# A change to a kernel

A Trainium2 kernel in raw Bass. Each change is traced through the code before it is run; then its result is given, and at the end why.

## The inputs

From the reference program:

~~~python
kernel_name = 'mk_pixart_resid_d1_seqx_r8_8ba66b'
~~~

The reference program's inputs, by name, type and shape:

~~~text
x: float32 [128, 64, 128]
cond_1024: float32 [128, 128]
ctx_1024: float32 [128, 64, 128]
L0_xcond_attn1_wq: float32 [128, 1024]
L0_xcond_attn1_wk: float32 [128, 1024]
L0_xcond_attn1_wv: float32 [128, 1024]
L0_xcond_attn1_wo: float32 [1024, 128]
L0_xcond_attn1_bo: float32 [128]
L0_xcond_attn2_wq: float32 [128, 1024]
L0_xcond_attn2_wk: float32 [128, 1024]
L0_xcond_attn2_wv: float32 [128, 1024]
L0_xcond_attn2_wo: float32 [1024, 128]
L0_xcond_attn2_bo: float32 [128]
L0_xcond_ff_w1: float32 [128, 1024]
L0_xcond_ff_b1: float32 [1024]
L0_xcond_ff_w2: float32 [512, 128]
L0_xcond_ff_b2: float32 [128]
L0_xcond_norm1_w: float32 [128, 256]
L0_xcond_norm1_b: float32 [256]
L0_xcond_norm2_w: float32 [128, 256]
L0_xcond_norm2_b: float32 [256]
L0_xcond_norm3_w: float32 [128, 256]
L0_xcond_norm3_b: float32 [256]
L0_ffn_wqkv: float32 [24, 128]
L0_ffn_w1: float32 [8, 704, 128]
L0_ffn_w2: float32 [8, 128, 352]
~~~

## The kernel

This version passes the check below. Parts that the changes do not touch are left out, as marked.

~~~python
from contextlib import ExitStack
from itertools import count
import concourse.bass as bass
from concourse import mybir
F32 = mybir.dt.float32
F32R = mybir.dt.float32r
U32 = mybir.dt.uint32
ALU = mybir.AluOpType
ACT = mybir.ActivationFunctionType
AX_X = mybir.AxisListType.X
P = 128
EPS = 1e-5
def pixart_block_moe(nc, t_in, out):
    x_d, cond_d, ctx_d = t_in["x"], t_in["cond_1024"], t_in["ctx_1024"]
    B, S, D = x_d.shape
    assert D == P and ctx_d.shape[1] == S == 64
    INNER = t_in["L0_xcond_attn1_wq"].shape[1]
    DH = 64
    H = INNER // DH
    HG = 8
    HH = HG // 2
    DFF = t_in["L0_xcond_ff_w2"].shape[0]
    FT = DFF // P
    E, F2, _ = t_in["L0_ffn_w1"].shape
    F = F2 // 2
    CT = 512
    NT = CT // P
    NC = B * S // CT
    SCALE = float(DH) ** -0.5
    UNITS = 2 * H // HG
# ... lines 31 to 43 left out
    REG = [(b - a) * CT + P for a, b in GROUPS]
# ... lines 45 to 49 left out
    WS = 2 * F + 3 * P
# ... lines 51 to 54 left out
    with ctx:
        def sem(name):
            return ctx.enter_context(nc.semaphore(name))
# ... lines 58 to 89 left out
        cum = sb("cum", [P, E])
        rowtab = sb("rowtab", [1, TILES], mybir.dt.int32)
        wtab = sb("wtab", [1, TILES], mybir.dt.int32)
        rows = sb("rows", [P, 2, NT, RW])
        RAWS = 4
        raw_1 = sb("raw_1", [P, RAWS, 6, P])
        raw_2 = sb("raw_2", [P, RAWS, F])
        TMX = TB * BODIES[0]
        tb_hr = sb("tb_hr", [P, 2 * TMX * E])
        tb2 = tb_hr[0:1].rearrange("p (k n e) -> p k n e", k=2, e=E)
        hr = tb_hr[:, 0:CT]
        tb3 = sb("tb3", [1, 4, TMX])
        n1 = CT * (GROUPS[0][1] - GROUPS[0][0]) // P
        tb1 = tb_hr[0:1, 0:E * n1].rearrange("p (e n) -> p e n", e=E)
# ... lines 104 to 115 stand in the diff
            WR = sa("WR", [P, 3 * E])
            b_o = sa("b_o", [P, 2, D])
            b_1 = sa("b_1", [P, 2 * FT])
            b_2 = sa("b_2", [P, 1])
            with ExitStack() as working:
                def sw(name, shape, dt=F32):
                    return sb(name, shape, dt, working)
                kp = sw("kp", [P, HG, CT])
                vp = sw("vp", [P, 2 * NT, CT])
                pr = sw("pr", [P, NT, CT])
# ... lines 126 to 132 stand in the diff
                tmp = sw("tmp", [P, NT, D])
                res = sw("res", [P, NT, D])
                y1r = sw("y1r", [P, NT, D])
                y2r = sw("y2r", [P, NT, D])
                gl = sw("gl", [P, 2, CT], F32R)
                oT = sw("oT", [P, CT])
                htm = sw("htm", [P, NT, D])
                st = sw("st", [P, NT, 6])
                lv = [sw(f"lv{k}", [P, 8 if k else 12, NT]) for k in range(4)]
                rt_o = sw("rt_o", [P, NT, E])
                mx = sw("mx", [P, 2, HG])
                sm = sw("sm", [P, NT, HG])
            with ExitStack() as staging:
                def sg(name, shape, dt=F32):
                    return sb(name, shape, dt, staging)
                raw, rawo = [], []
                for a in range(2):
                    raw.append([sg(f"raw{a}{k}", [P, INNER]) for k in range(3)])
                    rawo.append(sg(f"rawo{a}", [P, H // 2, D]))
                raw1 = sg("raw1", [P, 2 * DFF])
                raw2 = sg("raw2", [P, FT, D])
                rawr = sg("rawr", [3 * E, D])
                wT = [[sg(f"wT{a}{k}", [P, H // 2, P]) for k in range(3)] for a in range(2)]
                rawn = sg("rawn", [P, 3, 2 * D])
                brow = sg("brow", [1, 3, 2 * D])
                rawc = sg("rawc", [B, D])
                condT = sg("condT", [P, B])
                emb = sg("emb", [B, 3, 2 * D])
                ones = sg("ones", [1, P])
        with ExitStack() as phase_b:
# ... lines 163 to 169 stand in the diff
            wt = sbb("wt", [P, 2, 2 * F])
            wd = sbb("wd", [P, 2, 3 * P])
            ux = sbb("ux", [P, 2, 3 * P])
            yo = sbb("yo", [P, TB, D])
            tg = sbb("tg", [P, TB], U32)
            cb = [[sbb(f"cb{q}{k}", [P, NT * D]) for k in range(3)] for q in range(4)]
        psum = [ctx.enter_context(nc.psum_tensor(f"ps{i}", [P, CT], F32)) for i in range(8)]
        psS, psM, psT, psF, psO = psum[0:2], psum[2], psum[3:6], psum[6], psum[7]
        RINGS = ([psS[0], *psT, psF, psS[1]], [psS[0], *psT, psF, psS[1]], [psF, *psT], [psT[2], psT[0], psT[1]])
        FIRST_KEYS = [psum[5], psum[6], psum[3]]
        consts, identity = sem("consts"), sem("identity")
        ld_w = [sem(f"ld_w{a}") for a in range(2)]
        ld_m, ld_n = sem("ld_m"), sem("ld_n")
        ld_b = sem("ld_b")
        su_pe, su_act, su_dve = sem("su_pe"), sem("su_act"), sem("su_dve")
        emb_w = sem("emb_w")
        ld_x, ld_c, ld_xa, ld_xn, ld_y1 = sem("ld_x"), sem("ld_c"), sem("ld_xa"), sem("ld_xn"), sem("ld_y1")
        ld_mod = [sem(f"ld_mod{n}") for n in range(3)]
# ... lines 188 to 194 stand in the diff
        backf = sem("backf")
        y1_done, y2_done, u_done, x1_done = sem("y1_done"), sem("y2_done"), sem("u_done"), sem("x1_done")
        stat = [sem(f"stat{k}") for k in range(4)]
        rstd = [sem(f"rstd{k}") for k in range(4)]
        nrm = [sem(f"nrm{k}") for k in range(4)]
        mods = [sem(f"mods{k}") for k in range(3)]
# ... lines 201 to 207 stand in the diff
        rt_qk, rt_peak, rt_sub, rt_exp = sem("rt_qk"), sem("rt_peak"), sem("rt_sub"), sem("rt_exp")
        rt_tot, rt_mul, rt_rec, rt_done = sem("rt_tot"), sem("rt_mul"), sem("rt_rec"), sem("rt_done")
        st_x1, st_xn, st_y1 = sem("st_x1"), sem("st_xn"), sem("st_y1")
        ld_u, st_u = sem("ld_u"), sem("st_u")
        made, rk, rx = sem("made"), sem("rk"), sem("rx")
        rt_ge, rt_idx, rt_gate, rt_id = sem("rt_ge"), sem("rt_idx"), sem("rt_gate"), sem("rt_id")
        rw_cp, pl_done, pl_out = sem("rw_cp"), sem("pl_done"), sem("pl_out")
        st_rows, st_pad = sem("st_rows"), sem("st_pad")
        DM = 16 * NG
        tb, tb_pad, tb_done = sem("tb"), sem("tb_pad"), sem("tb_done")
        ld_e = [sem(f"ld_e{r}") for r in range(RAWS)]
        eu_pe, eu_act, wa_cp, wg_cp, wd_cp = sem("eu_pe"), sem("eu_act"), sem("wa_cp"), sem("wg_cp"), sem("wd_cp")
        xl = [sem(f"xl{r}") for r in range(TB)]
        xt_pe, xt_cp, tg_cp = sem("xt_pe"), sem("xt_cp"), sem("tg_cp")
# ... lines 222 to 229 left out
        def mm3(ps, w, m, first=True, last=True, add=False):
            for n, (i, j) in enumerate([(1, 0), (0, 1), (0, 0)]):
                mm = nc.tensor.matmul(ps, w(i), m(j), start=(first and n == 0), stop=(last and n == 2))
            return mm
        def f32(ap):
            return ap.bitcast(F32)
# ... lines 236 to 241 left out
        def attention_tiles(a):
            return ([("T", a, k, g) for k in range(3) for g in range(H // 8)]
                    + [("M", a, g) for g in range(H // 4)] + [("V", a, g) for g in range(H // 4)])
        tiles += attention_tiles(0)
        N1 = len(tiles)
        NV = N1 - H // 4
        tiles += attention_tiles(1) + [("E", 1), ("E", 2), ("R",)]
# ... lines 249 to 255 left out
        places = [(NC + 1, 0, HG)] * 2 + [(i, u, h) for i in (NC + 1, NC + 2) for u in range(4) for h in range(HG + 1) if (i, u) != (NC + 1, 0)]
# ... lines 257 to 262 left out
        def ln_bank(c, k):
            return psO if first(c) and k == 0 else psM
# ... lines 265 to 273 left out
        def glu_buffers(c, f):
            if c_last(c) and f % 2:
                return htm[:].rearrange("p t d -> p (t d)"), cT[:]
# ... lines 277 to 287 left out
        def after(i, u):
            return (i, u + 1) if u < 3 else (i + 1, 0)
# ... lines 290 to 294 left out
            return 4 * i - 2 + u
        def rounds(engine, body):
            for i in range(4):
                body(i)
            with engine.Fori(4, NC - 1) as i:
                body(i)
            for i in range(NC - 1, NC + 3):
                body(i)
        def k_count(i, u, h):
            return HG * seq(i, u) + h + 1
        EARLY = 2
        def v_count(i, u, s):
            return 2 * NT * seq(i, u) + s + 1
        def products(i, u):
            return ([("v", s) for s in range(2 * NT)] if live(i, u) else []) + ([("k", h) for h in range(HG)] if live(*after(i, u)) else [])
# ... lines 310 to 319 stand in the diff
                  ((None, 3, "place", pl_out),))
        def place_at(c):
            return (1, 2) if isinstance(c, int) and c > NC - 3 else (4, 5)
        def misc_free(i, u):
            return [(done, i - lag + 1) for _, lag, _, done in STAGES[u] if ok(i - lag)]
        parts, room = [], 0
        for n in (3 * E, E * E, E, E, E):
            parts.append(oT[:, room:room + NT * n].rearrange("p (t n) -> p t n", t=NT))
            room += NT * n
        assert room <= CT
        mixed, qk4, rt_max, rt_sum, rt_dot = parts
        qk4 = qk4.rearrange("p t (a b) -> p t a b", a=E)
        def x1_free(c):
            return [(glu_lo, FT * (c + 1))]
        def gate_free(c):
            return [(st_x1, 16 * c), (nrm[3], c)] if not first(c) else []
        @block.sync
        def _(sp):
# ... lines 338 to 341 left out
            def store_emb(lo, hi):
                last = t_of[("E", hi - 1)]
                sp.wait_ge(su_act, last + 1)
                sp.wait_ge(su_dve, last + 1)
                sp.dma_start(emb_s[:, lo * 2 * D:hi * 2 * D], emb[:, lo:hi, :].rearrange("p n k -> p (n k)")).then_inc(emb_w, 16)
# ... lines 347 to 379 left out
            def load_experts(lo, hi):
                for e in range(lo, hi):
# ... lines 382 to 393 left out
            def load_some(lo, hi):
                for n in range(lo, hi):
# ... lines 396 to 421 left out
            def round_(i):
# ... lines 423 to 462 left out
                if ok(i):
                    if not first(i):
                        sp.wait_ge(cx, i)
# ... lines 466 to 542 left out
        def _(pe):
            pe.wait_ge(consts, 3)
            pe.wait_ge(identity, 2)
            def setup(lo, hi):
                for n, tile in enumerate(tiles):
                    if lo <= n < hi:
                        setup_tile(n, tile)
            def setup_tile(n, tile):
                ps = setup_bank(n)
                if n >= 4:
                    pe.wait_ge(su_dve, n - 3)
                if tile[0] == "T":
                    _, a, k, g = tile
                    pe.wait_ge(ld_w[a], 64)
                    for i in range(4):
                        mm = nc.tensor.transpose(ps[:, i * P:(i + 1) * P], raw[a][k][:, (4 * g + i) * P:(4 * g + i + 1) * P], ident[:])
                elif tile[0] in "MV":
                    kind, a, g = tile
                    pe.wait_ge(su_dve, t_of[("T", a, 2, 1)] + 1)
                    for i in range(4):
                        h = 8 * (g // 2) + 2 * i + g % 2
                        lo = 64 * (h % 2)
                        w = wT[a][1 if kind == "M" else 2][lo:lo + 64, h // 2, :]
                        m = wT[a][0][lo:lo + 64, h // 2, :] if kind == "M" else rawo[a][lo:lo + 64, h // 2, :]
                        mm = nc.tensor.matmul(ps[:, i * P:(i + 1) * P], w, m, start=True, stop=True)
                elif tile[0] == "R":
                    pe.wait_ge(ld_m, 112)
                    mm = nc.tensor.transpose(ps[:, 0:3 * E], rawr[:], ident[0:3 * E, 0:3 * E])
                elif tile[0] == "C":
                    pe.wait_ge(ld_n, 48)
                    mm = nc.tensor.transpose(ps[:, 0:B], rawc[:], ident[:])
                else:
                    pe.wait_ge(su_dve, t_of[("C",)] + 1)
                    if tile[1]:
                        pe.wait_ge(ld_m, 112)
                    nc.tensor.matmul(ps[:, 0:2 * D], condT[:], rawn[:, tile[1], :], start=True, stop=False)
                    mm = nc.tensor.matmul(ps[:, 0:2 * D], ones[:], brow[:, tile[1], :], start=False, stop=True)
                mm.then_inc(su_pe, 1)
            def wait(w):
                pe.wait_ge(*w)
            def keys(i, u, h, bank):
                a, g = divmod(u, 2)
                if a == 0:
# ... lines 586 to 602 stand in the diff
                    pe.wait_ge(kp_done, k_count(i, u, HG - 1))
                    if u == 2:
                        pe.wait_ge(hx_hi[1], i)
                if not (isinstance(n, int) and n < 2):
                    pe.wait_ge(sub_done, n - 1)
                for s in range(2):
                    cols = slice(p * P + 64 * s, p * P + 64 * s + 64)
                    mm = nc.tensor.matmul(psS[p % 2][64 * s:64 * s + 64, :].rearrange("p (h k) -> p h k", h=HG),
                                          hf[u // 2][:, cols], kp[:, :, cols], start=True, stop=True)
                mm.then_inc(s_done, 1)
            def turn(i, u, p):
                n = 4 * seq(i, u) + p
                for w in left_in(i, u, psT[p]) if p < 3 else [(pt_done, n - 2)]:
                    wait(w)
                pe.wait_ge(prob_done, n + 1)
                for k in range(4):
                    mm = nc.tensor.transpose(psT[p % 3][:, k * P:(k + 1) * P], pr[:, p, k * P:(k + 1) * P], ident[:])
                mm.then_inc(T_done, 1)
            def weigh(i, u, p):
                n = 4 * seq(i, u) + p
                a, g = divmod(u, 2)
                if p == 0 and u == 0 and ok(i - 2):
                    pe.wait_ge(y2_done, i - 1)
# ... lines 626 to 632 stand in the diff
                                              vp[:, 2 * p + s, m * D:(m + 1) * D], start=(g == 0 and p == 0 and m == 0), stop=(g == 1 and p == NT - 1 and m == 3))
                if g == 1 and p == NT - 1:
                    mm.then_inc(o_done[a], 1)
            def turn4(bank, done, src):
                for k in range(4):
                    mm = nc.tensor.transpose(bank[:, k * P:(k + 1) * P], src(k), ident[:])
                mm.then_inc(done, 1)
            def back(c, ready, done):
                pe.wait_ge(ready, c + 1)
                turn4(psM, done, lambda k: oT[:, k * P:(k + 1) * P])
            def ln_turn(c, k):
                pe.wait_ge(*((nrm[3], c + 1) if k == 3 else (mods[k], 2 * c + 2)))
                turn4(psM, hx[k], lambda t: rows[:, 0, t, 0:D] if k == 3 else (h1 if k == 0 else htm)[:, t, :])
            def glu_up(c, f):
                n = FT * c + f
# ... lines 648 to 654 left out
                for bank, col in zip(glu_banks(c, f), (f * P, DFF + f * P)):
                    mm = mm3(bank[:], lambda k: W1[:, k, col:col + P], lambda k: h3[:, k, :])
                mm.then_inc(ff_done, 1)
            def glu_down(c, f):
                pe.wait_ge(glu_lo, FT * c + f + 1)
                mm3(psF[:], lambda k: W2[:, k, f, :], lambda k: glu_buffers(c, f)[1][:, k, :], first=f == 0, last=f == FT - 1).then_inc(f2_done, 1)
            def router(c):
                for t in range(NT):
                    mm = nc.tensor.matmul(psM[:, t * 3 * E:(t + 1) * 3 * E], hr[:, t * P:(t + 1) * P], WR[:], start=True, stop=True)
                mm.then_inc(rm_done, 1)
            def place(c):
                bank = psM
                pe.wait_ge(rk, RS * c + 16)
                counted = isinstance(c, int) and c in (GROUPS[0][1], NC - 1)
                if counted:
                    pe.wait_ge(rx, 3)
                    sums = [tot[:]] if c == GROUPS[0][1] else [mc[:, NT - 1, :], ms[:, NT - 1, :]]
                    for k, m in enumerate(sums):
                        nc.tensor.matmul(bank[:, NT * E:NT * E + E], allone[:], m, start=k == 0, stop=k == len(sums) - 1)
                nc.tensor.matmul(bank[:, 0:NT * E], tri[:], ms[:].rearrange("p t e -> p (t e)"), start=True, stop=False)
                nc.tensor.matmul(bank[:, 0:NT * E], allone[:], mc[:].rearrange("p t e -> p (t e)"), start=False, stop=True).then_inc(pl_done, 1)
# ... lines 676 to 680 left out
            def expert_turn(e):
                r = e % RAWS
                if e == 0:
                    pe.wait_ge(sub_done, 4 * seq(NC - 1, 3) + 4)
                    pe.wait_ge(glu, FT * (NC - 2))
                pe.wait_ge(ld_e[r], 48 * (e // RAWS + 1))
                bank = expert_bank(e, 0)
                for j in range(4):
                    mm = nc.tensor.transpose(bank[:, j * P:(j + 1) * P], raw_1[:, r, j, :], ident[:])
                mm.then_inc(eu_pe, 1)
                bank = expert_bank(e, 1)
                nc.tensor.transpose(bank[:, 0:P], raw_1[:, r, 4, :], ident[:])
                nc.tensor.transpose(bank[:, P:P + 64], raw_1[0:64, r, 5, :], ident[0:64, 0:64])
                mm = nc.tensor.transpose(bank[:, P + 64:2 * P + 64], raw_2[:, r, 0:P], ident[:])
                mm.then_inc(eu_pe, 1)
                bank = expert_bank(e, 2)
                nc.tensor.transpose(bank[:, 0:P], raw_2[:, r, P:2 * P], ident[:])
                mm = nc.tensor.transpose(bank[0:F - 2 * P, P:2 * P], raw_2[:, r, 2 * P:F], ident[:])
                mm.then_inc(eu_pe, 1)
# ... lines 700 to 705 left out
            def up(n, r):
                b = r % 2
                used = None if isinstance(n, int) and n < 2 else n - 2
                if isinstance(n, int) and n - GLU_TILE in (0, 1):
                    pe.wait_ge(glu, FT * NC - 1 + n - GLU_TILE)
# ... lines 711 to 719 left out
            def half_up(bank, r, at):
                for k, w in FK:
                    mm = nc.tensor.matmul(bank[0:w, k * P:(k + 1) * P], wt[:, r % 2, at + k * P:at + k * P + w], xT[:, r % 2, :], start=True, stop=True)
                mm.then_inc(up_pe, 1)
            def down(n, r):
# ... lines 725 to 728 left out
                for k, w in FK:
                    mm = nc.tensor.matmul(bY[:, 0:D], ux[0:w, r % 2, k * P:(k + 1) * P], wd[0:w, r % 2, k * P:(k + 1) * P],
                                          start=k == 0, stop=k == 2)
                mm.then_inc(y_pe, 1)
# ... lines 733 to 749 left out
            def slot(i, u):
                here, last, then = live(i, u), live(*before(i, u)), live(*after(i, u))
# ... lines 752 to 755 left out
                if u == 0 and ok(i - 3) and not c_last(i - 3):
                    glu_down(i - 3, FT - 1)
                if here:
                    if u == 3 and ok(i - 2):
                        pe.wait_ge(glu, FT * (i - 2) + 1)
                    if u == 0 and ok(i - 3):
                        pe.wait_ge(glu, FT * (i - 2))
                    scores(i, u, 0)
                for p in range(NT):
                    if here and p < NT - 1:
                        scores(i, u, p + 1)
                    if last:
                        weigh(li, lu, p)
                def product(kind, x):
                    made, banks = products(i, u), RINGS[u]
# ... lines 771 to 777 stand in the diff
                        pe.wait_ge(sub_done, 4 * seq(i, u) + 3 + psS.index(bank))
                    elif bank in psS and isinstance(i, int) and i == NC:
                        pe.wait_ge(eu_act, 3 * E)
                    elif bank is psF and u < 2 and ok(i - 3):
                        pe.wait_ge(f2_out, i - 2)
                    if kind == "v":
                        values(i, u, x, bank)
                    else:
                        keys(*after(i, u), x, bank)
                if here:
                    for s in range(2 * NT):
                        product("v", s)
                def misc(lag, stage, evacuated=None):
                    if ok(i - lag):
                        for w in misc_free(i, u)[:evacuated] if evacuated else misc_free(li, lu):
                            wait(w)
                        stage(i - lag)
                def turn_context(c):
                    pe.wait_ge(ld_c, 16 * (c + 1))
                    turn4(psM, cx, lambda k: c_in[:, k, :])
# ... lines 798 to 804 left out
                for h in range(HG):
# ... lines 806 to 820 left out
                    if u == 2 and h == 3 and ok(i - 2) and not c_last(i - 2):
                        if here:
# ... lines 823 to 825 left out
                    if at_glu(i, u, h):
                        pe.wait_ge(hx_lo[2], NC)
                        pe.wait_ge(f2_out, NC - 1)
                        for f in range(FT):
                            glu_up(NC - 1, f)
                        for f in range(FT - 2):
                            glu_down(NC - 1, f)
                    if glu_here and h in (1, 3, 5):
                        if here and h == 1:
# ... lines 835 to 838 left out
                    if u == 3 and ok(i - 3) and h == place_at(i - 3)[0]:
                        for w in misc_free(li, lu):
                            wait(w)
                        place(i - 3)
                    fill(i, u, h)
                    if at_glu(i, u, h):
                        for f in range(FT - 2, FT):
                            glu_down(NC - 1, f)
                fill(i, u, HG)
# ... lines 848 to 852 left out
            for h in range(HG):
                if h == 2:
                    pe.wait_ge(su_dve, N1)
                if h >= len(FIRST_KEYS):
                    pe.wait_ge(kp_done, h + 1 - len(FIRST_KEYS))
# ... lines 858 to 865 left out
        def _(act):
            def copy(o, i):
                return nc.scalar.activation(o, i, ACT.Copy)
            def setup(lo, hi):
                for n, tile in enumerate(tiles):
                    if lo <= n < hi:
                        setup_copy(n, tile)
            def setup_copy(n, tile):
                ps = setup_bank(n)
                act.wait_ge(su_pe, n + 1)
                if tile[0] == "T":
                    _, a, k, g = tile
                    op = copy(wT[a][k][:, 4 * g:4 * g + 2, :].rearrange("p a b -> p (a b)"), ps[:, 0:2 * P])
                elif tile[0] == "M":
                    _, a, g = tile
# ... lines 881 to 887 stand in the diff
                    op = copy(condT[:, 0:B // 2], ps[:, 0:B // 2])
                else:
                    op = copy(emb[:, tile[1], D:2 * D], ps[:, D:2 * D])
                op.then_inc(su_act, 1)
            def exp(i, u, p):
                act.wait_ge(sub_done, 4 * seq(i, u) + p + 1)
                nc.scalar.activation(pr[:, p, :], pr[:, p, :], ACT.Exp, scale=SCALE).then_inc(exp_done, 1)
            def turn_hi(i, u, p):
# ... lines 896 to 903 stand in the diff
            def ln_hi(c, k):
                act.wait_ge(hx[k], c + 1)
                if k != 2:
                    copy(hr if k == 3 else hf[k][:], ln_bank(c, k)[:]).then_inc(hx_hi[k], 1)
                if k in (0, 2):
                    copy((hk if k == 0 else h3)[:, 0, :], ln_bank(c, k)[:]).then_inc(hx_hi[k], 1)
            def glu_act(c, f):
                n = FT * c + f
                if f == 0:
                    for w in gate_free(c):
                        act.wait_ge(*w)
                if c_last(c) and f > 1:
                    act.wait_ge(glu_lo, n - 1)
                elif f > 0 and not c_last(c):
                    act.wait_ge(glu_lo, n)
                act.wait_ge(ff_done, n + 1)
                nc.scalar.activation(glu_buffers(c, f)[0], glu_banks(c, f)[1][:], ACT.Gelu, bias=b_1[:, FT + f:FT + f + 1]).then_inc(gel, 1)
            def glu_split(c, f):
                n = FT * c + f
# ... lines 923 to 926 left out
                copy(halves[:, 0, :], gate).then_inc(glu_hi, 1)
            def glu_rows(c):
                glu_act(c, 0)
                for f in range(1, FT):
                    glu_act(c, f)
                    glu_split(c, f - 1)
                glu_split(c, FT - 1)
            def out_glu(c):
                act.wait_ge(f2_done, FT * c + FT)
# ... lines 936 to 938 left out
            def mix_out(c):
                act.wait_ge(rm_done, c + 1)
                copy(oT[:, 0:NT * 3 * E], psM[:, 0:NT * 3 * E]).then_inc(mix_cp, 1)
            def router_exp(c):
                act.wait_ge(rt_sub, c + 1)
                nc.scalar.activation(qk4, qk4, ACT.Exp).then_inc(rt_exp, 1)
            def rows_copy(c):
                act.wait_ge(nrm[3], c + 1)
                copy(rows[:, 1, :, 0:D], rows[:, 0, :, 0:D]).then_inc(rw_cp, 1)
            def gate_exp(c):
                act.wait_ge(rk, RS * c + 12)
                nc.scalar.activation(rdf[:], rdf[:], ACT.Exp).then_inc(rt_ge, 1)
            def expert_copy(e):
                if e == 0:
                    act.wait_ge(st_xn, 16 * NC)
                for k, (lo, hi) in enumerate(((0, 4 * P), (4 * P, 2 * F + P), (2 * F + P, WS))):
                    act.wait_ge(eu_pe, 3 * e + k + 1)
# ... lines 956 to 962 stand in the diff
                act.wait_ge(xt_pe, n + 1)
                if not (isinstance(n, int) and n < 2):
                    act.wait_ge(up_pe, 2 * n - 2)
                copy(xT[:, r % 2, :], bX[:, 0:P]).then_inc(xt_cp, 1)
            places_now = [act.alloc_register(f"a{next(serial)}") for r in range(TB)]
            def place_of(r):
                return act.snap(places_now[r % TB], min_val=0, max_val=(E - 1) * WS)
            def load_places(n, r):
                act.reg_load(places_now[r % TB:r % TB + 4], wtab[0:1, n:n + 4] if isinstance(n, int) else wtab[0:1, bass.ds(n, 4)])
            def copy_a(n, r):
                if not (isinstance(n, int) and n < 2):
                    act.wait_ge(up_pe, 2 * n - 3)
                copy(wt[:, r % 2, 0:F], WEf[:, bass.ds(place_of(r), F)]).then_inc(wa_cp, 1)
            def silu(n, r):
# ... lines 977 to 1007 left out
            def slot(i, u):
                here, last, then = live(i, u), live(*before(i, u)), live(*after(i, u))
# ... lines 1010 to 1015 left out
                if here:
# ... lines 1017 to 1025 left out
                for h in range(HG + 1):
# ... lines 1027 to 1036 left out
                    if h < HG and then:
                        keys_hi(*after(i, u), h, bank_of(i, u, "k", h))
                    if isinstance(i, int) and (i, u) == (NC, 0) and h < HG:
# ... lines 1040 to 1044 left out
            for h in range(HG):
# ... lines 1046 to 1048 left out
            copy(W1[:, 0, :], raw1[:]).then_inc(su_act, 1)
            copy(W2[:, 0], raw2[:]).then_inc(su_act, 1)
# ... lines 1051 to 1059 left out
        @block.vector
        def _(dve):
            tensor = nc.vector.tensor_tensor
            nc.vector.memset(half[:], -0.5).then_inc(consts, 1)
            nc.vector.memset(ones[:], 1.0).then_inc(consts, 1)
            nc.vector.memset(eps[:], EPS).then_inc(consts, 1)
            def setup(lo, hi):
                for n, tile in enumerate(tiles):
                    if lo <= n < hi:
                        setup_rest(n, tile)
            def setup_rest(n, tile):
                ps = setup_bank(n)
                dve.wait_ge(su_act, n + 1)
                if tile[0] == "T":
                    _, a, k, g = tile
# ... lines 1075 to 1081 stand in the diff
                    op = tensor(lo, ps[:].rearrange("p (a b) -> p a b", a=4), f32(hi), ALU.subtract)
                elif tile[0] == "R":
                    op = nc.vector.tensor_copy(WR[:, 2 * E:], ps[:, 2 * E:3 * E])
                elif tile[0] == "C":
                    op = nc.vector.tensor_copy(condT[:, B // 2:], ps[:, B // 2:B])
                else:
                    op = nc.vector.tensor_scalar(emb[:, tile[1], 0:D], ps[:, 0:D], 1.0, None, ALU.add)
                op.then_inc(su_dve, 1)
            def heads(ap):
                return ap.rearrange("p (h k) -> p h k", h=HG)
            def peak(i, u, p):
                n = 4 * seq(i, u) + p
                dve.wait_ge(s_done, n + 1)
                nc.vector.tensor_reduce(mx[:, p % 2, :], heads(psS[p % 2][:]), AX_X, ALU.max).then_inc(max_done, 1)
                dve.wait_ge(max_done, n + 1)
                tensor(heads(pr[:, p, :]), heads(psS[p % 2][:]), mx[:, p % 2, :].unsqueeze(2).broadcast_to([P, HG, 64]), ALU.subtract).then_inc(sub_done, 1)
            def total(i, u, p):
                n = 4 * seq(i, u) + p
                dve.wait_ge(exp_done, n + 1)
# ... lines 1101 to 1106 stand in the diff
                    nc.vector.bn_stats(s[:, t, :], src[:, t, :]).then_inc(stat[k], 1)
                dve.wait_ge(stat[k], z + 4)
                me, M2e, mo, M2o = s[:, :, 1], s[:, :, 2], s[:, :, 4], s[:, :, 5]
                tensor(v[:, 0, :], me, mo, ALU.add).then_inc(stat[k], 1)
                tensor(v[:, 1, :], me, mo, ALU.subtract).then_inc(stat[k], 1)
                tensor(v[:, 2, :], M2e, M2o, ALU.add).then_inc(stat[k], 1)
                dve.wait_ge(stat[k], z + 7)
                nc.vector.tensor_scalar(v[:, 4, :], v[:, 0, :], 0.5, None, ALU.mult).then_inc(stat[k], 1)
                nc.vector.scalar_tensor_tensor(v[:, 3, :], v[:, 1, :], D / 4.0, v[:, 1, :], ALU.mult, ALU.mult).then_inc(stat[k], 1)
                dve.wait_ge(stat[k], z + 9)
                tensor(v[:, 0, :], v[:, 2, :], v[:, 3, :], ALU.add).then_inc(stat[k], 1)
                dve.wait_ge(stat[k], z + 10)
                nc.vector.tensor_scalar(v[:, 5, :], v[:, 0, :], 1.0 / D, None, ALU.mult).then_inc(stat[k], 1)
                nc.vector.tensor_scalar(v[:, 6, :], v[:, 0, :], 1.0 / D, EPS, ALU.mult, ALU.add).then_inc(stat[k], 1)
            def ln_norm(k, src, dst):
                v = lv[k]
                for t in range(NT):
                    op = nc.vector.tensor_scalar(dst[:, t, :], src[:, t, :], v[:, 4, t:t + 1], v[:, 7, t:t + 1], ALU.subtract, ALU.mult)
# ... lines 1125 to 1144 left out
            def ln_lo(c, k):
                dve.wait_ge(hx_hi[k], 2 * c + 2 if k == 0 else c + 1)
                dst = hk if k == 0 else h3
                tensor(dst[:, 1, :], ln_bank(c, k)[:], f32(dst[:, 0, :]), ALU.subtract).then_inc(hx_lo[k], 1)
# ... lines 1149 to 1171 left out
            def after_glu(c):
# ... lines 1173 to 1176 left out
                tensor(tmp[:], tiles3(psM[:]), res[:], ALU.add).then_inc(x1_done, 1)
# ... lines 1178 to 1185 left out
            def glu_mul(c, f):
                dve.wait_ge(gel, FT * c + f + 1)
                gate = glu_buffers(c, f)[0]
                nc.vector.scalar_tensor_tensor(gate, glu_banks(c, f)[0][:], b_1[:, f:f + 1], gate, ALU.add, ALU.mult).then_inc(glu, 1)
            def glu_split_lo(c, f):
                dve.wait_ge(glu_hi, FT * c + f + 1)
                gate, halves = glu_buffers(c, f)
                tensor(halves[:, 1, :], gate, f32(halves[:, 0, :]), ALU.subtract).then_inc(glu_lo, 1)
            def glu_rows(c):
                glu_mul(c, 0)
                for f in range(1, FT):
                    glu_mul(c, f)
                    glu_split_lo(c, f - 1)
                glu_split_lo(c, FT - 1)
            def context(c):
                dve.wait_ge(cx_hi, c + 1)
                tensor(cT[:, 1, :], psM[:], f32(cT[:, 0, :]), ALU.subtract).then_inc(cx_lo, 1)
# ... lines 1203 to 1231 left out
            def counts(c):
                rstep(c, 12, tensor(rdf[:], rtop[:, 1, :], rtop[:, 0, :], ALU.subtract))
# ... lines 1234 to 1241 left out
            def place_out(c):
                bank = psM
                dve.wait_ge(pl_done, c + 1)
                g = int(isinstance(c, int) and c >= GROUPS[0][1])
                if isinstance(c, int) and c in (GROUPS[0][1], NC - 1):
                    nc.vector.tensor_copy(cnt[:], bank[:, NT * E:NT * E + E])
                tensor(rpos[:], bank[:, 0:NT * E].rearrange("p (t e) -> p t e", t=NT), base[:, g, :].unsqueeze(1).broadcast_to(PTE), ALU.add).then_inc(pl_out, 1)
# ... lines 1249 to 1265 left out
            def table_a(g, pause):
                n = CT * (GROUPS[g][1] - GROUPS[g][0]) // P
# ... lines 1268 to 1299 left out
            def table_d(g, pause):
                n = TB * BODIES[g]
                own = slice(TB * START[g], TB * START[g] + n)
                expert, before_, local, row = (tb3[0:1, k, 0:n] for k in range(4))
                pause()
                tstep(tensor(local, jj[0:1, 0:n], before_, ALU.subtract))
# ... lines 1306 to 1316 left out
                tstep(nc.vector.tensor_scalar(before_, expert, float(E - 1), float(WS), ALU.min, ALU.mult))
# ... lines 1318 to 1326 left out
            def place_of(r):
                return dve.snap(places_now[r % TB], min_val=0, max_val=(E - 1) * WS)
# ... lines 1329 to 1358 left out
            def slot(i, u):
                here, last, then = live(i, u), live(*before(i, u)), live(*after(i, u))
                li, lu = before(i, u)
                for p in range(NT):
                    if u == 2 and p == 2 and ok(i - 3):
                        router_peak(i - 3)
                    if here:
                        peak(i, u, p)
                    if u == 1 and p == 0 and ok(i - 3):
                        norm4(i - 3)
                    if p >= 4 - EARLY and here:
                        total(i, u, p + EARLY - 4)
                def stats2(c):
                    dve.wait_ge(y1_done, c + 1)
                    ln_stats(1, c, y1r)
                def stats3(c):
                    dve.wait_ge(y2_done, c + 1)
                    ln_stats(2, c, y2r)
                hooks = {0: ((1, 2, after_attn2), (5, 1, context), (7, 3, after_glu)),
                         1: ((4, 2, stats3), (6, 2, norm3), (8, -1, ln1_stats)),
                         2: ((1, 0, after_attn1), (2, 3, router_sum), (4, 3, router_dot), (3, 2, lambda c: ln_lo(c, 2)), (4, -1, ln1), (6, 2, lambda c: c_last(c) or glu_mul(c, 0)), (7, 2, lambda c: c_last(c) or glu_split_lo(c, 0)), (8, -1, lambda c: ln_lo(c, 0)), (8, 3, top_first)),
                         3: ((0, 3, top_second), (1, 3, counts), (4, 0, stats2), (place_at(i - 3)[1], 3, place_out), (6, 3, gates), (7, 0, norm2))}[u]
                if isinstance(i, int) and (i, u) == (NC, 0):
                    table_a(0, no_pause)
# ... lines 1383 to 1388 stand in the diff
                    if u == 3 and ok(i - 2) and not c_last(i - 2) and h in (3, 5, 7):
                        glu_mul(i - 2, h // 2)
                    if u == 3 and ok(i - 2) and not c_last(i - 2) and h in (4, 6, 8):
                        glu_split_lo(i - 2, h // 2 - 1)
# ... lines 1393 to 1400 stand in the diff
            ln1_norm(0)
            setup(NE, NV - H // 4)
            ln1_mod(0)
            setup(NV - H // 4, NV)
            ln_lo(0, 0)
            setup(NV, N1)
            setup(N1, NSU)
            dve.wait_ge(su_act, NSU + 1)
            tensor(W1[:, 1, :], raw1[:], f32(W1[:, 0, :]), ALU.subtract).then_inc(su_dve, 1)
            dve.wait_ge(su_act, NSU + 2)
            tensor(W2[:, 1], raw2[:], f32(W2[:, 0]), ALU.subtract).then_inc(su_dve, 1)
            rounds(dve, lambda i: [slot(i, u) for u in range(4)])
            def combine(q, nth, done):
                dve.wait_ge(ld_cb[q], 48 * nth)
                tensor(cb[q][0][:], cb[q][0][:], cb[q][1][:], ALU.add).then_inc(cb_done, 1)
# ... lines 1416 to 1444 left out
        def _(pool):
# ... lines 1446 to 1449 left out
            nc.gpsimd.memset(allone[:], 1.0).then_inc(made, 1)
            nc.gpsimd.memset(tri[:], 1.0).then_inc(made, 1)
            nc.gpsimd.memset(mc[:], 0.0).then_inc(rx, 1)
            nc.gpsimd.memset(zrow[:], 0.0).then_inc(made, 1)
            nc.gpsimd.memset(rows[:], 0.0).then_inc(made, 1)
            nc.gpsimd.memset(chunk_ids[:], CT).then_inc(made, 1)
            pool.wait_ge(made, 5)
            nc.gpsimd.affine_select(out=tri[:], in_=tri[:], compare_op=ALU.is_gt, fill=0.0, base=0,
                                    pattern=[[1, P]], channel_multiplier=-1).then_inc(made, 1)
            nc.gpsimd.memset(zrow[:].bitcast(U32)[:, D + 1:D + 2], 2 * B * S).then_inc(made, 1)
            rows_u, xr_u = rows[:].bitcast(U32), xr[:].bitcast(U32)
            def number(dst, pattern, start, by):
                n = [count for _, count in pattern]
                size = int(n[0] * (n[1] if len(n) > 1 else 1))
                src = iot[:, 0:size] if len(n) == 1 else iot[:, 0:size].rearrange("p (a b) -> p a b", a=n[0])
                nc.gpsimd.iota(src, pattern=pattern, base=start, channel_multiplier=by).then_inc(made, 1)
                made_n[0] += 1
                pool.wait_ge(made, made_n[0])
                nc.gpsimd.tensor_copy(dst, src).then_inc(made, 1)
                made_n[0] += 1
                pool.wait_ge(made, made_n[0])
# ... lines 1471 to 1481 left out
            def prob(i, u, p):
                pool.wait_ge(rec_done, 4 * seq(i, u) + p + 1)
                v = pr[:, p, :].rearrange("p (h k) -> p h k", h=HG)
                tensor(v, v, sm[:, p, :].unsqueeze(2).broadcast_to([P, HG, 64]), ALU.mult).then_inc(prob_done, 1)
# ... lines 1486 to 1521 left out
            def router_sub(c):
                pool.wait_ge(rt_peak, c + 1)
                tensor(qk4, qk4, pairs(rt_max, 3), ALU.subtract).then_inc(rt_sub, 1)
# ... lines 1525 to 1532 left out
            def row_ids(c):
                if first(c):
                    pool.wait_ge(made, made_n[0])
# ... lines 1536 to 1578 left out
            def slot(i, u):
                here = live(i, u)
# ... lines 1581 to 1586 left out
                for h in range(HG + 1):
                    if h < NT and here:
# ... lines 1589 to 1618 left out
def kernel(**inputs):
# ... lines 1620 to 1625 left out
    for name in _INS:
        a = _np.ascontiguousarray(inputs[name])
        arrays[f"in_{name}_dram"] = a
        t_in[name] = nc.dram_tensor(f"in_{name}_dram", a.shape, _mybir.dt.from_np(a.dtype), kind="ExternalInput").ap()
    out = nc.dram_tensor("out_dram", inputs["x"].shape, _mybir.dt.float32, kind="ExternalOutput").ap()
# ... lines 1631 to 1633 left out
~~~

## The check

Each version is built for the chip and then run in the instruction-level simulator with its race detector on. The run must end, and the outputs must be finite and agree with the reference within bounds. A version can fail by a data race, a semaphore race, a deadlock, NaN or inf, wrong values, a read of memory that it has not written, or a refusal by the build. The simulator fills memory that was never written with NaN and refuses most reads of bytes that still belong to an earlier tile. The race detector takes semaphore waits and drains, with what follows from them, as order. Queue order serves between TensorE's matmuls and transposes, except in the row-tile case below; on another engine it does not order a compute instruction's write after an earlier compute instruction's read, whatever the distance. It also counts as data races, when nothing orders them, two engines on one PSUM bank and 32-partition quadrant, reads included; two matmuls from different row tiles of one tiling mode into one bank and quadrant; and two Pool instructions in which different Q7 cores both read or both write the same 16 partitions, the cores being counted from each operand's start partition. A wait on an engine's compute instruction covers its earlier compute instructions. Most reads of SBUF or PSUM bytes last written under another tensor's name are refused, padding included.

## Change 1, to the kernel above

~~~diff
--- before.py
+++ after.py
@@ -104,12 +104,12 @@
         with ExitStack() as phase_a:
             def sa(name, shape, dt=F32):
                 return sb(name, shape, dt, phase_a)
-            M0, V0 = sa("M0", [P, 2, H, D], F32R), sa("V0", [P, H, D])
+            M0, V0 = sa("M0", [P, 2, H, D], F32R), sa("V0", [P, 2, H, D], F32R)
             hk = sa("hk", [P, 2, CT], F32R)
             hf0 = sa("hf0", [P, CT])
             x_in = sa("x_in", [P, NT, D])
             h1 = sa("h1", [P, NT, D])
-            M1, V1 = sa("M1", [P, 2, H, D], F32R), sa("V1", [P, H, D])
+            M1, V1 = sa("M1", [P, 2, H, D], F32R), sa("V1", [P, 2, H, D], F32R)
             Mw, Vw = [M0, M1], [V0, V1]
             W1 = sa("W1", [P, 2, 2 * DFF], F32R)
             W2 = sa("W2", [P, 2, FT, D], F32R)
@@ -126,7 +126,6 @@
                 pt = sw("pt", [P, NT, CT])
                 hf = [hf0, sw("hf1", [P, CT])]
                 cT = sw("cT", [P, 2, CT], F32R)
-                cf = sw("cf", [P, CT])
                 c_in = sw("c_in", [P, NT, D])
                 mod = sw("mod", [P, NT, 2 * D])
                 h3 = sw("h3", [P, 2, CT], F32R)
@@ -163,7 +162,7 @@
             def sbb(name, shape, dt=F32):
                 return sb(name, shape, dt, phase_b)
             WE = sbb("WE", [P, E, WS])
-            skip = sbb("skip", [P, 3 * H * D + 4 * DFF + 2 * FT * D + 2 * D + 64 + 32])
+            skip = sbb("skip", [P, 8 * H * D + 3 * CT + 2 * NT * D - E * WS + 4 * DFF + 2 * FT * D + 2 * D + 64 + 32])
             xr = sbb("xr", [P, TB, RW])
             xT = sbb("xT", [P, 2, P])
             sl = sbb("sl", [P, 2, 3 * P])
@@ -188,7 +187,7 @@
         s_done, max_done, sub_done, exp_done = sem("s_done"), sem("max_done"), sem("sub_done"), sem("exp_done")
         sum_done, rec_done, prob_done = sem("sum_done"), sem("rec_done"), sem("prob_done")
         T_done, pt_done = sem("T_done"), sem("pt_done")
-        v_done, vp_done = sem("v_done"), sem("vp_done")
+        v_done, vp_even, vp_odd = sem("v_done"), sem("vp_even"), sem("vp_odd")
         k_done, kp_done = sem("k_done"), sem("kp_done")
         o_done = [sem(f"o_done{a}") for a in range(2)]
         bias_done = [sem(f"bias_done{a}") for a in range(2)]
@@ -201,7 +200,7 @@
         hx = [sem(f"hx{k}") for k in range(4)]
         hx_hi = [sem(f"hx_hi{k}") for k in range(4)]
         hx_lo = [sem("hx_lo0"), None, sem("hx_lo2")]
-        cx, cx_hi, cx_lo, cx_f = sem("cx"), sem("cx_hi"), sem("cx_lo"), sem("cx_f")
+        cx, cx_hi, cx_lo = sem("cx"), sem("cx_hi"), sem("cx_lo")
         ff_done, gel, glu, glu_hi, glu_lo = sem("ff_done"), sem("gel"), sem("glu"), sem("glu_hi"), sem("glu_lo")
         f2_done, f2_out = sem("f2_done"), sem("f2_out")
         rm_done, mix_cp = sem("rm_done"), sem("mix_cp")
@@ -310,10 +309,13 @@
         def bank_of(i, u, kind, x):
             return RINGS[u][products(i, u).index((kind, x)) % len(RINGS[u])]
         def emptied(i, u, kind, x):
-            return (vp_done, v_count(i, u, x)) if kind == "v" else (kp_done, k_count(*after(i, u), x))
+            return [(vp_even, v_count(i, u, x)), (vp_odd, v_count(i, u, x))] if kind == "v" else [(kp_done, k_count(*after(i, u), x))]
         def left_in(i, u, bank):
             made = [at for at in products(i, u) if bank_of(i, u, *at) is bank]
-            return [emptied(i, u, *made[-1])] if made else []
+            return emptied(i, u, *made[-1]) if made else []
+        def half_of(s):
+            t, e = divmod(s, 2)
+            return t, slice(64 * e, 64 * e + 64)
         STAGES = (((2, 1, "ln2", hx_hi[1]), (4, 1, "context", cx_lo), (6, 3, "backf", x1_done)),
                   ((4, 3, "ln4", hx_hi[3]), (7, 3, "router", mix_cp)),
                   ((2, 2, "ln3", hx_lo[2]), (6, -1, "ln1", hx_lo[0])),
@@ -586,17 +588,15 @@
                     pe.wait_ge(hx_lo[0], i + 1)
                 else:
                     pe.wait_ge(cx_lo, i)
-                    pe.wait_ge(cx_f, i)
                 src = hk if a == 0 else cT
                 mm3(bank[:], lambda k: Mw[a][:, k, g * HG + h, :], lambda k: src[:, k, :]).then_inc(k_done, 1)
             def values(i, u, s, bank):
                 a, g = divmod(u, 2)
-                src = hf0 if a == 0 else cf
-                for e in range(2):
-                    heads = slice(HG * g + HH * e, HG * g + HH * e + HH)
-                    mm = nc.tensor.matmul(bank[64 * e:64 * e + 64, :], src[:, 64 * s:64 * s + 64],
-                                          Vw[a][:, heads, :].rearrange("p h d -> p (h d)"), start=True, stop=True)
-                mm.then_inc(v_done, 1)
+                t, e = divmod(s, 2)
+                heads = slice(HG * g + HH * e, HG * g + HH * e + HH)
+                src = hk if a == 0 else cT
+                mm3(bank[:], lambda k: src[:, k, t * P:(t + 1) * P],
+                    lambda k: Vw[a][:, k, heads, :].rearrange("p h d -> p (h d)")).then_inc(v_done, 1)
             def scores(i, u, p):
                 n = 4 * seq(i, u) + p
                 if p == 0:
@@ -626,7 +626,8 @@
                 if p == 0 and u == 2:
                     pe.wait_ge(y1_done, i + 1 if ok(i) else NC)
                 pe.wait_ge(pt_done, n + 1)
-                pe.wait_ge(vp_done, v_count(i, u, 2 * p + 1))
+                pe.wait_ge(vp_even, v_count(i, u, 2 * p + 1))
+                pe.wait_ge(vp_odd, v_count(i, u, 2 * p + 1))
                 for m in range(4):
                     for s in range(2):
                         mm = nc.tensor.matmul(psO[64 * s:64 * s + 64, p * D:(p + 1) * D], pt[:, p, m * P + 64 * s:m * P + 64 * s + 64],
@@ -771,7 +772,8 @@
                     j = made.index((kind, x))
                     bank = banks[j % len(banks)]
                     if j >= len(banks):
-                        wait(emptied(i, u, *made[j - len(banks)]))
+                        for w in emptied(i, u, *made[j - len(banks)]):
+                            wait(w)
                     elif bank in psT and last:
                         pe.wait_ge(pt_done, 4 * seq(li, lu) + (4, 2, 3)[psT.index(bank)])
                     elif bank in psS and here:
@@ -881,7 +883,7 @@
                     op = copy(Mw[a][:, 0, 8 * (g // 2) + g % 2:8 * (g // 2) + 8:2, :], ps[:].rearrange("p (a b) -> p a b", a=4))
                 elif tile[0] == "V":
                     _, a, g = tile
-                    op = copy(Vw[a][:, HH * g:HH * g + 2, :], ps[:, 0:2 * P].rearrange("p (a b) -> p a b", a=2))
+                    op = copy(Vw[a][:, 0, HH * g:HH * g + HH, :], ps[:].rearrange("p (a b) -> p a b", a=HH))
                 elif tile[0] == "R":
                     op = copy(WR[:, 0:2 * E], ps[:, 0:2 * E])
                 elif tile[0] == "C":
@@ -896,8 +898,9 @@
                 act.wait_ge(T_done, 4 * seq(i, u) + p + 1)
                 copy(pt[:, p, :], psT[p % 3][:]).then_inc(pt_done, 1)
             def values_hi(i, u, s):
+                t, rows_to = half_of(s)
                 act.wait_ge(v_done, v_count(i, u, s))
-                copy(vp[:, s, :], bank_of(i, u, "v", s)[:]).then_inc(vp_done, 1)
+                copy(vp[rows_to, 2 * t, :], bank_of(i, u, "v", s)[0:64, :]).then_inc(vp_even, 1)
             def keys_hi(i, u, h, bank):
                 act.wait_ge(k_done, k_count(i, u, h))
                 copy(kp[:, h, :], bank[:]).then_inc(kp_done, 1)
@@ -956,7 +959,6 @@
                     copy(WE[:, e, lo:hi], psS[(3 * e + k) % 2][:, 0:hi - lo]).then_inc(eu_act, 1)
             def context(c):
                 act.wait_ge(cx, c + 1)
-                copy(cf[:], psM[:]).then_inc(cx_f, 1)
                 copy(cT[:, 0, :], psM[:]).then_inc(cx_hi, 1)
             bA, bX, bY = (psum[3], psum[0]), psum[5], psum[7]
             def copy_x(n, r):
@@ -1075,7 +1077,8 @@
                     op = nc.vector.tensor_copy(wT[a][k][:, 4 * g + 2:4 * g + 4, :].rearrange("p a b -> p (a b)"), ps[:, 2 * P:])
                 elif tile[0] == "V":
                     _, a, g = tile
-                    op = nc.vector.tensor_copy(Vw[a][:, HH * g + 2:HH * g + HH, :], ps[:, 2 * P:].rearrange("p (a b) -> p a b", a=2))
+                    hi, lo = (Vw[a][:, k, HH * g:HH * g + HH, :] for k in range(2))
+                    op = tensor(lo, ps[:].rearrange("p (a b) -> p a b", a=HH), f32(hi), ALU.subtract)
                 elif tile[0] == "M":
                     _, a, g = tile
                     hi, lo = (Mw[a][:, k, 8 * (g // 2) + g % 2:8 * (g // 2) + 8:2, :] for k in range(2))
@@ -1101,6 +1104,10 @@
                 nc.vector.tensor_reduce(sm[:, p, :], heads(pr[:, p, :]), AX_X, ALU.add).then_inc(sum_done, 1)
                 dve.wait_ge(sum_done, n + 1)
                 nc.vector.reciprocal(sm[:, p, :], sm[:, p, :]).then_inc(rec_done, 1)
+            def values_odd(i, u, s):
+                t, rows_to = half_of(s)
+                dve.wait_ge(v_done, v_count(i, u, s))
+                nc.vector.tensor_copy(vp[rows_to, 2 * t + 1, :], bank_of(i, u, "v", s)[64:128, :]).then_inc(vp_odd, 1)
             def ln_stats(k, c, src):
                 z, v, s = 12 * c, lv[k], st
                 for t in range(NT):
@@ -1383,6 +1390,12 @@
                     table_b(0, no_pause)
                     table_c(0, no_pause)
                     table_d(0, no_pause)
+                if here:
+                    total(i, u, 2)
+                    values_odd(i, u, 0)
+                    total(i, u, 3)
+                    for s in range(1, 2 * NT):
+                        values_odd(i, u, s)
                 for h in range(HG + 1):
                     if at_glu(i, u, h):
                         glu_rows(NC - 1)
@@ -1393,8 +1406,6 @@
                     for at, lag, stage in hooks:
                         if at == h and ok(i - lag):
                             stage(i - lag)
-                    if h < NT - EARLY and here:
-                        total(i, u, h + EARLY)
                     fill(i, u, h)
             setup(0, NE)
             ln1_stats(0)
~~~

### Trace

1. Hunks in order.
 - V0 and V1 become `[P, 2, H, D]` F32R.
 - `cf` goes.
 - `skip` gets a new size.
 - `vp_done` splits into `vp_even` and `vp_odd`; `cx_f` goes.
 - `emptied` and `left_in` return lists; `half_of` is new.
 - `keys` loses the cx_f wait; `values` becomes `mm3` over hk or cT into a whole bank.
 - `weigh` and `product` wait on both semaphores.
 - Setup V tile: ACT writes the high half, DVE the low half.
 - `values_hi` copies partitions 0:64 into `vp[rows_to, 2t]`; `context` loses one copy.
 - `values_odd` on DVE copies partitions 64:128 into `vp[rows_to, 2t+1]`.
 - `total(2)` and `total(3)` move ahead of the h loop.

2. Is the layout of vp kept? Before, `values(s)` put sequence s, head half e, at partitions 64e. Now s=0 gives t=0, e=0: `src[:, k, 0:128]` holds tokens of sequences 0 and 1, so bank rows 0:64 are sequence 0 and 64:128 are sequence 1. They go to vp[0:64, 0] and vp[0:64, 1]. s=1 fills vp[64:128, 0] and [64:128, 1]. s=7 (t=3, e=1) fills vp[64:128, 6] and [64:128, 7]. The heads slice is the old one, so the contents match.

3. Are the matmul operands legal? Weights are 128 columns of F32R, the moving side is HH*D = 512, and the output is one bank of 512 fp32. The terms (1,0), (0,1), (0,0) start once and stop once, as in `keys`.

4. Who writes V before its first read? ACT copies the whole `ps` into half 0 and DVE waits `su_act, n + 1` before subtracting into half 1. PE waits `su_dve, N1` in the prologue, which covers every V tile of attention 0. Tile counts on su_act and su_dve are unchanged, one increment each, and DVE already wrote part of V1 before, so the existing waits on su_dve cover the new half too.

5. Can ACT and DVE collide on the bank? Both wait only `v_done`. ACT reads quadrants 0 and 1, DVE quadrants 2 and 3. The Trainium skill's PSUM page says different quadrants of one bank may be accessed at once. The start partitions are 0 and 64 with 64 rows; they move between halves, and no rule on the Trainium skill's pages forbids that.

6. Is each bank free before PE rewrites it? For u=3 the ring has 3 banks: product 3 waits `emptied` of v0, meaning vp_even and vp_odd ≥ v_count(0). For u=0 the ring has 6: psS[0] holds j=0, 6, 12. j=12 is a key, issued after both waits for v6. Slot (0,1) is the odd case: if (0,2) is not live, no keys follow, so v6 stays in psS[0]. Could scores of (1,0) overwrite it unwaited? Slot (0,2) runs `weigh` of (0,1), and p=3 waits both semaphores for s=7, before (1,0). `turn` takes its bank's list through `left_in`. Closed.

7. Does weigh(p) see both halves? It reads vp entries 2p and 2p+1, filled by products 2p and 2p+1. It waits both semaphores to v_count(2p+1); for p=0 that is 16·0/2+2 = 2, for p=3 it is 8. Each semaphore has a single incrementing engine in order. The next slot's vp writes wait v_done, which follows the prior slot's weigh on PE.

8. hk now lives through slot (i,1). Is it overwritten too early? The next ln1 is a u=2 stage; ACT waits `hx[0]`, incremented by PE after the (i,1) values, and DVE waits hx_hi. Readiness: `keys` for (i,0) waits hx_lo[0] ≥ i+1 on PE earlier. hf0 is still written for scores.

9. cT is read up to slot (i,3). The next `context` is in slot (i+1,0), where ACT waits `cx` from a PE transpose issued after those values. Readiness: keys wait `cx_lo ≥ i` before the values of (i,2). The last chunk's GLU uses cT as a buffer, but ACT waits ff_done there, from PE work in a later round than the (NC,3) values. psM is still released through cx_lo, which follows cx_hi.

10. Overlay of phase B. From the printed slices F=352 and WS=1088; E=8 and H=16 fit the rest. WE is 8704 floats. Before, M0 4096 + V0 2048 + hk 1024 + hf0 512 + x_in 512 + h1 512 = 8704. Now that group is 10752 and M1+V1 is 8192, total 18944. WE plus the head of `skip` is 8704 + 16384 + 1536 + 1024 − 8704 = 18944, so xr still starts where kp starts, to within the padding of the small tiles. WE now covers M0, V0 and hk half 0. Their last reads, in (NC-1,1), precede the expert turns, which wait `sub_done` of (NC-1,3), and ACT waits eu_pe.

11. Removing cf moves c_in and later tensors down 512 floats, over staging. mod goes from 14848 to 14336 and still lies on wT11 and wT12. c_in now touches wT10 and wT11, both last read by the same M tiles. res moves to 16896, on brow, which E tiles read as late as condT. y2r and gl move onto emb; they are written after norms whose modulation is loaded from the stored emb. st and lv start at 20480, beyond the end of staging near 18700. The SP load lines are left out, so the exact first waits cannot be quoted. On printed lines no new conflict appears.

12. Space: +16 KiB for V, −2 KiB for cf. Phase A plus working is about 43200 floats, or 172.8 KB. The outer tensors are partly left out, so the total cannot be formed; the printed ones add roughly 8000 floats, and about 10000 would fit in 208 KiB.

13. Deadlock on DVE? `peak` 0..3 finish, then total(2) waits exp 2, then values_odd(0), total(3) waiting exp 3, then values_odd(1..7). PE issues all eight v products before its h loop and waits only on psT copies, sub_done, f2_out and emptied. In u=3, v3 needs vp_odd of v0, which comes before total(3); v4 needs v1, after total(3). If ACT issued values_hi(4) before exp(3), a cycle would close; the ACT slot lines are left out. With exp(3) near values_hi(0), it flows. The printed lines show no cycle: exp needs only sub_done, and DVE hooks come after the values, while PE products need none of them.

14. Weighing: the forecast is a pass. The riskiest new access is DVE's read of bank partitions 64:128 against PE's next write, closed by `for w in emptied(...)` and by weigh's `vp_odd` wait. What remains is the unseen outer space total and the unseen ACT order.

Verdict before the run: it passes the check (chance of passing: 77 in 100).

### Result

The version passed the check. It also gave the right result on a Trainium2 chip.

## Why change 1 passed

A near version failed with a data race:

~~~text
RaceCondition: Single-core race (core 0)
WRITE(xr) without proper synchronization with prior op READ(pr) which is DVE instruction #3220, but this WRITE is only synchronized with DVE instructions through #3217. The current op is SDMA packets on HWDGE queue of SP (qSPDynamicHW) engines 0,1,2,3,4,5,6,7,8,9,10,11,12,13,14,15 (#304 on engine 0).
Prior Instruction I-13972 : DVE TensorReduce wait:S[exp_done]>=253 out=[dt.float32@sm_set:[[32, 128], [1, 8]]] in=[dt.float32@pr_set:[[2048, 128], [64, 8], [1, 64]]] op=AluOpType.add axis=AxisListType.X  update:S[sum_done]++1
[cut]
~~~

From that version to this one:

~~~diff
--- before.py
+++ after.py
@@ -163,5 +163,5 @@
                 return sb(name, shape, dt, phase_b)
             WE = sbb("WE", [P, E, WS])
-            skip = sbb("skip", [P, 4 * H * D + 4 * H * D + 2 * CT + CT + 2 * NT * D - E * WS + 4 * H * D + 4 * DFF + 2 * FT * D + 2 * D + 64 + 32])
+            skip = sbb("skip", [P, 8 * H * D + 3 * CT + 2 * NT * D - E * WS + 4 * DFF + 2 * FT * D + 2 * D + 64 + 32])
             xr = sbb("xr", [P, TB, RW])
             xT = sbb("xT", [P, 2, P])
~~~

The easiest place to break was the phase B overlay. Doubling V0 and V1 moves `kp`, and `skip` must put `xr` back in `kp`.

With H=16 (`UNITS = 2 * H // HG`, four units), the blocks from M0 through V1 hold 8·H·D + 3·CT + 2·NT·D = 18944 floats. `WE` plus the first terms of `skip` give the same, and the remaining terms cover W1, W2, b_o and the padded small tiles.

The near version's `skip` had one more `4 * H * D`, 8192 floats. `kp` and `vp` are 4096 floats each, so its `xr` started in `pr`. The message fits: the SP DMA writing `xr` was ordered with DVE only through #3217, while DVE #3220, `total`'s reduce, still read `pr`.

In this version the DMA starts in `kp`, which the printed code lets ACT write and PE read, with no DVE access. The loader's waits are left out, so that they cover the `kp` readers rests on the simulator pass; the chip run gave the right result.

The deciding rule is the checker's, shown in the message: bytes that an engine's compute instruction has read need, before a DMA or another engine reuses them, a wait or an explicit drain, or what follows from these, covering that engine's last read. The placement is arithmetic from the code.

The trace in hindsight. The forecast was right. Step 10 decided it: 18944 on both sides, "so xr still starts where kp starts"; the recount agrees, to within the padding of the small tiles. It did not ask what a wrong offset would hit, nor which waits guard the xr load, whose lines are left out.

Step 13 is false in "PE products need none of them": key products wait on `hx_lo[0]` and `cx_lo`, incremented by the `ln_lo` and `context` hooks. Those hooks run in earlier slots, so no cycle follows.

Step 11 rests on left-out load lines, step 12 on a guessed outer total, step 13 on the left-out ACT slot order. The result settles these: it fits, does not hang and shows no race.

To carry over. When a buffer grows in a phase whose memory a later phase overlays through a hand-sized filler, re-add both layouts to the first live tensor and check that its writer's waits cover the readers of the bytes it lands on.
